# A change to a kernel

A Trainium2 kernel in Tile for eight cores. Each change is traced through the code before it is run; then its result is given, and at the end why.

## The reference

~~~python
import numpy as np
import jax
import jax.numpy as jnp
def _softmax(x, axis=-1):
    return jax.nn.softmax(x, axis=axis)
def _gelu(x):
    return jax.nn.gelu(x, approximate=True)
def _silu(x):
    return jax.nn.silu(x)
def _sigmoid(x):
    return jax.nn.sigmoid(x)
def _layernorm(x, axis=-1, eps=1e-05):
    m = jnp.mean(x, axis=axis, keepdims=True)
    v = jnp.var(x, axis=axis, keepdims=True)
    return (x - m) / jnp.sqrt(v + eps)
def _scatter_add(tgt, idx, src, axis=0):
    return tgt.at[idx].add(src)
def _segment_sum(src, seg, n):
    return jax.ops.segment_sum(src, seg, n)
kernel_name = 'mk_recurrent_d1_jaxref_r8_259761'
def setup_float32(seed: int=0):
    np.random.seed(seed)
    _w = jnp.asarray
    def _L0_attn_setup():
        import jax, jax.numpy as jnp
        import numpy as np
        HID = 256
        H = 16
        KVH = 8
        D = HID // H
        WIN = 128
        KEEP = 0.33
        HOPS = 2
        ALPHA = 0.7
        NEG = -10000.0
        def _build_tls_mask(x):
            B, S, _ = x.shape
            norm = jnp.linalg.norm(x, axis=-1)
            mean = jnp.mean(x, axis=1, keepdims=True)
            mnorm = jnp.linalg.norm(mean, axis=-1)
            div = -jnp.sum(x * mean, axis=-1) / (norm * mnorm + 1e-06)
            score = ALPHA * norm + (1.0 - ALPHA) * div
            k = max(1, int(KEEP * S))
            _, idx = jax.lax.top_k(score, k)
            lm = jnp.zeros((B, S), bool).at[jnp.arange(B)[:, None], idx].set(True)
            for _ in range(HOPS):
                lm = lm | jnp.pad(lm[:, :-1], ((0, 0), (1, 0))) | jnp.pad(lm[:, 1:], ((0, 0), (0, 1)))
            i = jnp.arange(S)[:, None]
            j = jnp.arange(S)[None, :]
            causal = j <= i
            local = i - j < WIN
            mask = causal & (local | lm[:, None, :])
            return mask[:, None]
        key = jax.random.key(0)
        ks = jax.random.split(key, 5)
        B, S = (2, 256)
        s = 0.02
        return {'hidden_states': jax.random.normal(ks[0], (B, S, HID), jnp.float32), 'Wq': jax.random.normal(ks[1], (HID, HID), jnp.float32) * s, 'Wk': jax.random.normal(ks[2], (HID, KVH * D), jnp.float32) * s, 'Wv': jax.random.normal(ks[3], (HID, KVH * D), jnp.float32) * s, 'Wo': jax.random.normal(ks[4], (HID, HID), jnp.float32) * s}
    _L0_attn_in = _L0_attn_setup()
    def _L0_ffn_setup():
        import jax, jax.numpy as jnp
        import numpy as np
        D_MODEL = 256
        D_FF = 1024
        def absmean_quant(w):
            scale = jnp.mean(jnp.abs(w))
            mask = (jnp.abs(w) >= scale * 0.7).astype(w.dtype)
            return jnp.sign(w) * mask
        key = jax.random.key(0)
        k_x, k_w1, k_w2 = jax.random.split(key, 3)
        x = jax.random.normal(k_x, (4, 512, D_MODEL), dtype=jnp.float32)
        w1 = jax.random.normal(k_w1, (D_FF, D_MODEL), dtype=jnp.float32)
        b1 = jnp.zeros((D_FF,), dtype=jnp.float32)
        w2 = jax.random.normal(k_w2, (D_MODEL, D_FF), dtype=jnp.float32)
        b2 = jnp.zeros((D_MODEL,), dtype=jnp.float32)
        return {'x': x, 'w1': w1, 'b1': b1, 'w2': w2, 'b2': b2}
    _L0_ffn_in = _L0_ffn_setup()
    _d = {'L0_attn_hidden_states': _L0_attn_in['hidden_states'], 'L0_attn_Wq': _L0_attn_in['Wq'], 'L0_attn_Wk': _L0_attn_in['Wk'], 'L0_attn_Wv': _L0_attn_in['Wv'], 'L0_attn_Wo': _L0_attn_in['Wo'], 'L0_ffn_w1': _L0_ffn_in['w1'], 'L0_ffn_b1': _L0_ffn_in['b1'], 'L0_ffn_w2': _L0_ffn_in['w2'], 'L0_ffn_b2': _L0_ffn_in['b2']}
    _x0 = _d['L0_attn_hidden_states']
    _d['L0_attn_hidden_states'] = jax.random.normal(jax.random.fold_in(jax.random.key(0), 1), (4, 1024, 256), dtype=_x0.dtype)
    del _x0
    return _d
def reference_float32(L0_attn_hidden_states, L0_attn_Wq, L0_attn_Wk, L0_attn_Wv, L0_attn_Wo, L0_ffn_w1, L0_ffn_b1, L0_ffn_w2, L0_ffn_b2):
    def _L0_attn_ref(hidden_states, Wq, Wk, Wv, Wo):
        import jax, jax.numpy as jnp
        import numpy as np
        HID = 256
        H = 16
        KVH = 8
        D = HID // H
        WIN = 128
        KEEP = 0.33
        HOPS = 2
        ALPHA = 0.7
        NEG = -10000.0
        def _build_tls_mask(x):
            B, S, _ = x.shape
            norm = jnp.linalg.norm(x, axis=-1)
            mean = jnp.mean(x, axis=1, keepdims=True)
            mnorm = jnp.linalg.norm(mean, axis=-1)
            div = -jnp.sum(x * mean, axis=-1) / (norm * mnorm + 1e-06)
            score = ALPHA * norm + (1.0 - ALPHA) * div
            k = max(1, int(KEEP * S))
            _, idx = jax.lax.top_k(score, k)
            lm = jnp.zeros((B, S), bool).at[jnp.arange(B)[:, None], idx].set(True)
            for _ in range(HOPS):
                lm = lm | jnp.pad(lm[:, :-1], ((0, 0), (1, 0))) | jnp.pad(lm[:, 1:], ((0, 0), (0, 1)))
            i = jnp.arange(S)[:, None]
            j = jnp.arange(S)[None, :]
            causal = j <= i
            local = i - j < WIN
            mask = causal & (local | lm[:, None, :])
            return mask[:, None]
        B, S, _ = hidden_states.shape
        q = (hidden_states @ Wq).reshape(B, S, H, D).transpose(0, 2, 1, 3)
        k = (hidden_states @ Wk).reshape(B, S, KVH, D).transpose(0, 2, 1, 3)
        v = (hidden_states @ Wv).reshape(B, S, KVH, D).transpose(0, 2, 1, 3)
        k = jnp.repeat(k, H // KVH, axis=1)
        v = jnp.repeat(v, H // KVH, axis=1)
        mask = _build_tls_mask(hidden_states)
        scale = 1.0 / np.sqrt(D).astype(np.float32)
        scores = jnp.einsum('bhqd,bhkd->bhqk', q, k) * scale
        scores = scores + jnp.where(mask, jnp.float32(0.0), jnp.float32(NEG))
        probs = jax.nn.softmax(scores.astype(jnp.float32), axis=-1).astype(q.dtype)
        out = jnp.einsum('bhqk,bhkd->bhqd', probs, v)
        out = out.transpose(0, 2, 1, 3).reshape(B, S, HID)
        return out @ Wo
    def _L0_ffn_ref(x, w1, b1, w2, b2):
        import jax, jax.numpy as jnp
        import numpy as np
        D_MODEL = 256
        D_FF = 1024
        def absmean_quant(w):
            scale = jnp.mean(jnp.abs(w))
            mask = (jnp.abs(w) >= scale * 0.7).astype(w.dtype)
            return jnp.sign(w) * mask
        w1_q = absmean_quant(w1)
        w2_q = absmean_quant(w2)
        h = jnp.einsum('bsd,fd->bsf', x, w1_q) + b1
        h = jax.nn.gelu(h, approximate=False)
        out = jnp.einsum('bsf,df->bsd', h, w2_q) + b2
        return out
    x = L0_attn_hidden_states
    xn = _layernorm(x, axis=-1)
    s = _L0_attn_ref(xn, L0_attn_Wq, L0_attn_Wk, L0_attn_Wv, L0_attn_Wo)
    g = _silu(_L0_ffn_ref(xn, L0_ffn_w1, L0_ffn_b1, L0_ffn_w2, L0_ffn_b2))
    x = x + s * g
    return x
_drawn_inputs = setup_float32
def setup_float32(seed=0):
    import zlib
    import numpy as np
    out = dict(_drawn_inputs(seed))
    spreads = {'L0_ffn_b1': (0.0, 0.8), 'L0_ffn_b2': (0.0, 0.8)}
    factors = {}
    for name, (base, spread) in spreads.items():
        noise = np.random.default_rng([zlib.crc32(name.encode()), seed]).standard_normal(out[name].shape)
        drawn = base * np.exp(spread * noise) if base else spread * noise
        out[name] = jnp.asarray(drawn.astype(out[name].dtype))
    for name, factor in factors.items():
        out[name] = (out[name] * factor).astype(out[name].dtype)
    return out
def setup_inputs():
    return {k: jnp.asarray(v).astype(jnp.bfloat16) for k, v in setup_float32(0).items()}
def reference(**inputs):
    out = reference_float32(**{k: v.astype(jnp.float32) for k, v in inputs.items()})
    return jax.tree.map(lambda v: v.astype(jnp.bfloat16), out)
~~~

## The kernel

This version passes the check below.

~~~python
import numpy as np
import concourse.bass as bass
import concourse.tile as tile
from concourse import mybir
BF = mybir.dt.bfloat16
F32 = mybir.dt.float32
I32 = mybir.dt.int32
U16 = mybir.dt.uint16
ALU = mybir.AluOpType
ACT = mybir.ActivationFunctionType
BF_NP = mybir.dt.np(BF)
ET = mybir.EngineType
def input_shard_spec():
    return {"L0_attn_hidden_states": (("core_a", "core_b"), None, None)}
def _const_tables():
    tok = (2 * np.arange(64)[None, :] + np.arange(2)[:, None]).reshape(128)
    q = np.arange(64)[None, :]
    masks = np.zeros((2, 128, 2, 64), np.float32)
    for par in range(2):
        diag = tok[:, None] <= (2 * q + par)
        masks[par, :, 0] = diag
        masks[par, :, 1] = ~diag
    i, j = tok[:, None], tok[None, :]
    cst = np.zeros((128, 4, 128), np.float32)
    cst[:, 0] = np.eye(128)
    cst[:, 1] = np.abs(i - j) <= 2
    cst[:, 2] = (j + 128 - i) <= 2
    cst[:, 3] = (i + 128 - j) <= 2
    return masks.astype(BF_NP), cst.astype(BF_NP), np.eye(128, dtype=np.float32)
def kernel(tc, ins, outs):
    nc = tc.nc
    x = ins["L0_attn_hidden_states"]
    Wq, Wk, Wv, Wo = (ins["L0_attn_" + n] for n in ("Wq", "Wk", "Wv", "Wo"))
    w1, b1, w2, b2 = (ins["L0_ffn_" + n] for n in ("w1", "b1", "w2", "b2"))
    out = outs[0]
    V, S, T, G, SY = nc.vector, nc.scalar, nc.tensor, nc.gpsimd, nc.sync
    masks_np, cst_np, eye_np = _const_tables()
    masks_d = nc.inline_tensor(masks_np, name="c_masks")
    cst_d = nc.inline_tensor(cst_np, name="c_cst")
    eye_d = nc.inline_tensor(eye_np, name="c_eye")
    pools = []
    def pool(p):
        pools.append(p)
        return p.__enter__()
    cp = pool(tc.sbuf_pool(name="const", bufs=1))
    wp = pool(tc.sbuf_pool(name="work", bufs=2))
    pp = pool(tc.sbuf_pool(name="probs", bufs=1))
    sc = pool(tc.psum_pool(name="psc", bufs=2))
    av = pool(tc.psum_pool(name="pav", bufs=2))
    ms = pool(tc.psum_pool(name="pms", bufs=2))
    man = tc.manual_schedule(engines={ET.Activation})
    man.__enter__()
    def ct(shape, dt, name):
        return cp.tile(shape, dt, name=name)
    xk = ct([128, 8, 256], BF, "xk")
    xv = x[0].rearrange("(a q h) d -> h q a d", a=8, h=2)
    SY.dma_start(out=xk[0:64, 0:2, :], in_=xv[0, :, 0:2, :])
    S.dma_start(out=xk[64:128, 0:2, :], in_=xv[1, :, 0:2, :])
    cst = ct([128, 4, 128], BF, "cst")
    SY.dma_start(out=cst[:], in_=cst_d[:])
    ident = cst[:, 0, :]
    wq = ct([128, 2, 256], BF, "wq")
    wk = ct([128, 2, 128], BF, "wk")
    wv = ct([128, 2, 128], BF, "wv")
    S.dma_start(out=wk[:], in_=Wk.rearrange("(c p) n -> p c n", p=128))
    SY.dma_start(out=wq[:], in_=Wq.rearrange("(c p) n -> p c n", p=128))
    par_pe = T.partition_id() % 2
    par_sy = SY.partition_id() % 2
    for t0, t1 in ((2, 4), (4, 8)):
        SY.dma_start(out=xk[0:64, t0:t1, :], in_=xv[0, :, t0:t1, :])
        S.dma_start(out=xk[64:128, t0:t1, :], in_=xv[1, :, t0:t1, :])
        if t0 == 2:
            S.dma_start(out=wv[:], in_=Wv.rearrange("(c p) n -> p c n", p=128))
    w1n = ct([128, 8, 256], BF, "w1n")
    w2n = ct([128, 2, 1024], BF, "w2n")
    SY.dma_start(out=w1n[:], in_=w1.rearrange("(c p) d -> p c d", p=128))
    msk = ct([128, 2, 64], BF, "msk")
    SY.dma_start(out=msk[:], in_=masks_d[bass.ds(par_sy, 1)].rearrange("o p a q -> (o p) a q"))
    eye = ct([128, 128], F32, "eye")
    SY.dma_start(out=eye[:], in_=eye_d[:])
    SY.dma_start(out=w2n[:], in_=w2.rearrange("(c p) f -> p c f", p=128))
    b1r = ct([1, 1024], BF, "b1r")
    b2r = ct([1, 256], BF, "b2r")
    SY.dma_start(out=b1r[:], in_=b1[:].unsqueeze(0))
    SY.dma_start(out=b2r[:], in_=b2[:].unsqueeze(0))
    WoP = ct([128, 2, 256], BF, "WoP")
    SY.dma_start(out=WoP[:], in_=Wo.rearrange("(s p) c -> p s c", p=128))
    xo = ct([128, 4, 256], BF, "xo")
    xov = x[0].rearrange("(t m h) d -> h m t d", t=4, h=2)
    SY.dma_start(out=xo[:], in_=xov[bass.ds(par_sy, 1)].rearrange("o m t d -> (o m) t d"))
    warm = ct([128, 1], F32, "warm")
    V.memset(warm[:], 1.0)
    S.activation(warm[:], warm[:], ACT.Sqrt)
    eps = ct([128, 1], F32, "eps")
    V.memset(eps[:], 1e-5)
    ones = ct([128, 128], BF, "ones")
    G.memset(ones[:], 1.0)
    onesf = ct([128, 128], F32, "onesf")
    G.memset(onesf[:], 1.0)
    orow = ct([1, 512], BF, "orow")
    G.memset(orow[:], 1.0)
    WkP = ct([128, 2, 2, 4, 32], BF, "WkP")
    WqP = ct([128, 2, 2, 2, 4, 32], BF, "WqP")
    G.memset(WkP[:], 0.0)
    V.memset(WqP[:], 0.0)
    for c in range(2):
        G.tensor_copy(WkP[:, c, :, :, 0:16], wk[:, c, :].rearrange("p (s j d) -> p s j d", s=2, j=4))
    for c in range(2):
        for s in range(2):
            G.tensor_copy(
                WqP[:, c, s, :, :, 0:16],
                wq[:, c, 128 * s : 128 * s + 128].rearrange("p (j e d) -> p e j d", j=4, e=2),
            )
    KT = [ct([128, 2, 256], BF, f"KT{t}") for t in range(4)]
    QT = [ct([128, 2, 2, 128], BF, f"QT{t}") for t in range(4)]
    Va = [ct([128, 2, 8, 17], BF, f"Va{t}") for t in range(4)]
    Vl = [ct([128, 2, 8, 17], BF, f"Vl{t}") for t in range(4)]
    xn = [ct([128, 2, 256], BF, f"xn{t}") for t in range(4)]
    xT = ct([128, 2, 4, 2, 2, 64], BF, "xT")
    mv = ct([128, 8, 2], F32, "mv")
    rs = ct([128, 8], F32, "rs")
    ve = ct([128, 8], F32, "ve")
    for t in range(4):
        G.memset(Va[t][:, :, :, 16:17], 1.0)
    def rsqrt(y, v, n, iters):
        iv = wp.tile([128, n], I32, name="nr_i", tag=f"nri{n}")
        a = wp.tile([128, n], F32, name="nr_a", tag=f"nra{n}")
        V.tensor_scalar(iv[:], v.bitcast(I32), 1, None, ALU.logical_shift_right)
        V.tensor_scalar(y.bitcast(I32), iv[:], -1.0, 1597463007.0, ALU.mult, ALU.add)
        for _ in range(iters):
            V.tensor_tensor(a[:], y, y, ALU.mult)
            V.scalar_tensor_tensor(a[:], a[:], -0.5, v, ALU.mult, ALU.mult)
            V.scalar_tensor_tensor(y, a[:], 1.5, y, ALU.add, ALU.mult)
    def stats(t):
        st = wp.tile([128, 2, 6], F32, name="st")
        for a in range(2):
            V.bn_stats(st[:, a, :], xk[:, 2 * t + a, :])
            V.bn_aggr(mv[:, 2 * t + a, :], st[:, a, :])
    def rstd0():
        sd = ct([128, 2], F32, "sd0")
        S.activation(sd[:], mv[:, 0:2, 1], ACT.Sqrt, bias=eps[:])
        V.reciprocal(rs[:, 0:2], sd[:])
        V.tensor_scalar(ve[:, 0:2], mv[:, 0:2, 1], 1e-5, None, ALU.add)
    def rstd123(t0, t1):
        sl = slice(2 * t0, 2 * t1)
        V.tensor_scalar(ve[:, sl], mv[:, sl, 1], 1e-5, None, ALU.add)
        rsqrt(rs[:, sl], ve[:, sl], 2 * (t1 - t0), 2)
    def norm(t):
        for a in range(2):
            k = 2 * t + a
            V.tensor_scalar(xn[t][:, a, :], xk[:, k, :], mv[:, k, 0:1], rs[:, k : k + 1], ALU.subtract, ALU.mult)
        pt = ms.tile([128, 2, 256], BF, name="pt", tag="ms")
        for a in range(2):
            for c in range(2):
                T.transpose(pt[:, c, 128 * a : 128 * a + 128], xn[t][:, a, 128 * c : 128 * c + 128], ident)
        V.tensor_copy(xT[:, :, t].rearrange("p c u h q -> p c (u h q)"), pt[:])
    def proj(t):
        pk = ms.tile([128, 2, 256], F32, name="pk", tag="ms")
        for s in range(2):
            for c in range(2):
                T.matmul(
                    pk[:, s, :], WkP[:, c, s].rearrange("p j d -> p (j d)"), xT[:, c, t].rearrange("p u h q -> p (u h q)"),
                    start=(c == 0), stop=(c == 1),
                )
        if t < 1:
            S.copy(KT[t][:], pk[:])
        else:
            V.tensor_copy(KT[t][:], pk[:])
        pq = ms.tile([128, 4, 128], F32, name="pq", tag="ms")
        for se in range(4):
            for c in range(2):
                T.matmul(
                    pq[:, se, :], WqP[:, c, se // 2, se % 2].rearrange("p j d -> p (j d)"),
                    xT[:, c, t, :, bass.ds(par_pe, 1), :].rearrange("p u o q -> p u (o q)"),
                    start=(c == 0), stop=(c == 1),
                )
        V.tensor_copy(QT[t][:].rearrange("p s e q -> p (s e) q"), pq[:])
    def projv(t):
        pv = ms.tile([128, 2, 128], F32, name="pv", tag="ms")
        for a in range(2):
            for c in range(2):
                T.matmul(pv[:, a, :], xT[:, c, t, a].rearrange("p h q -> p (h q)"), wv[:, c, :], start=(c == 0), stop=(c == 1))
        V.tensor_copy(Va[t][:, :, :, 0:16], pv[:].rearrange("p a (g d) -> p a g d", g=8))
    P = {}
    def unit(t, kb, half):
        n = 64 if kb == 2 * t + 1 else 128
        tk, a = kb // 2, kb % 2
        with tc.high_priority():
            ps = sc.tile([128, 2, 512], F32, name="ps", tag="sc")
            for s in range(2):
                for jl in range(2):
                    j = 2 * half + jl
                    T.matmul(
                        ps[:, jl, 2 * n * s : 2 * n * (s + 1)],
                        KT[tk][32 * j : 32 * j + 16, s, 128 * a : 128 * a + 128],
                        QT[t][32 * j : 32 * j + 16, s, :, 128 - n : 128],
                        start=True, stop=True,
                    )
            pr = pp.tile([128, 2, 2, 2, n], BF, name="P", tag=f"P{n}", bufs=24 if n == 128 else 6)
            S.activation(pr[:].rearrange("p j s e q -> p j (s e q)"), ps[:, :, 0 : 4 * n], ACT.Exp, scale=0.25)
        P[t, kb, half] = pr
    lm = ct([128, 8], F32, "lm")
    MK = ct([128, 8, 128], BF, "MK")
    def select_scores():
        pm = ms.tile([128, 2], F32, name="pm", tag="ms")
        for c in range(2):
            for kb in range(8):
                T.matmul(pm[:, c : c + 1], xn[kb // 2][:, kb % 2, 128 * c : 128 * c + 128], ones[:, 0:1], start=(kb == 0), stop=(kb == 7))
        mean = ct([128, 2], F32, "mean")
        V.tensor_scalar(mean[:], pm[:], 1.0 / 1024, None, ALU.mult)
        mhl = ct([128, 2, 2], BF, "mhl")
        V.tensor_copy(mhl[:, :, 0], mean[:])
        V.tensor_tensor(mhl[:, :, 1], mean[:], mhl[:, :, 0], ALU.subtract)
        sq = ct([128, 2], F32, "sq")
        V.tensor_tensor(sq[:], mean[:], mean[:], ALU.mult)
        pd = ms.tile([128, 9, 2], F32, name="pd", tag="ms")
        for kb in range(8):
            for c in range(2):
                T.matmul(pd[:, kb, :], xT[:, c, kb // 2, kb % 2].rearrange("p h q -> p (h q)"), mhl[:, c, :], start=(c == 0), stop=(c == 1))
        T.matmul(pd[:, 8, :], onesf[:], sq[:], start=True, stop=True)
        dot = ct([128, 9], F32, "dot")
        V.tensor_reduce(dot[:], pd[:], axis=mybir.AxisListType.X, op=ALU.add)
        v9 = ct([128, 9], F32, "v9")
        y9 = ct([128, 9], F32, "y9")
        V.tensor_copy(v9[:, 0:8], mv[:, :, 1])
        V.tensor_copy(v9[:, 8:9], dot[:, 8:9])
        V.tensor_scalar(v9[:], v9[:], 1e-30, None, ALU.max)
        rsqrt(y9[:], v9[:], 9, 3)
        V.tensor_tensor(y9[:], y9[:], v9[:], ALU.mult)
        a8 = ct([128, 8], F32, "a8")
        V.tensor_tensor(a8[:], rs[:], rs[:], ALU.mult)
        V.scalar_tensor_tensor(a8[:], a8[:], -0.5, ve[:], ALU.mult, ALU.mult)
        V.scalar_tensor_tensor(a8[:], a8[:], 1.5, rs[:], ALU.add, ALU.mult)
        nrm = ct([128, 8], F32, "nrm")
        V.scalar_tensor_tensor(nrm[:], y9[:, 0:8], 16.0, a8[:], ALU.mult, ALU.mult)
        den = ct([128, 8], F32, "den8")
        V.tensor_scalar(den[:], nrm[:], y9[:, 8:9], 1e-6, ALU.mult, ALU.add)
        V.reciprocal(den[:], den[:])
        V.scalar_tensor_tensor(den[:], den[:], -0.3, dot[:, 0:8], ALU.mult, ALU.mult)
        scr = ct([128, 8], F32, "scr")
        V.scalar_tensor_tensor(scr[:], nrm[:], 0.7, den[:], ALU.mult, ALU.add)
        return scr
    def select_rank(scr):
        row = ct([128, 1024], F32, "row")
        for h in range(2):
            pr = ms.tile([128, 512], F32, name="prw", tag="ms")
            for k in range(4):
                kb = 4 * h + k
                T.matmul(pr[:, 128 * k : 128 * k + 128], scr[:, kb : kb + 1].to_broadcast([128, 128]), eye[:], start=True, stop=True)
            V.tensor_copy(row[:, 512 * h : 512 * h + 512], pr[:])
        C = ct([128, 8, 1024], BF, "C")
        for ib in range(8):
            V.tensor_scalar(C[:, ib, :], row[:], scr[:, ib : ib + 1], None, ALU.is_lt)
        pk = ms.tile([128, 8], F32, name="prk", tag="ms")
        for jb in range(8):
            for ib in range(8):
                T.matmul(pk[:, jb : jb + 1], C[:, ib, 128 * jb : 128 * jb + 128], ones[:, 0:1], start=(ib == 0), stop=(ib == 7))
        l0 = ct([128, 10], BF, "l0")
        G.memset(l0[:], 0.0)
        V.tensor_scalar(l0[:, 1:9], pk[:], 336.5, None, ALU.is_lt)
        pl = ms.tile([128, 8], F32, name="pl", tag="ms")
        for k in range(3):
            T.matmul(pl[:], cst[:, (2, 1, 3)[k], :], l0[:, k : k + 8], start=(k == 0), stop=(k == 2))
        V.tensor_scalar(lm[:], pl[:], 0.5, None, ALU.is_gt)
        for kb in range(8):
            V.tensor_scalar(MK[:, kb, 64:128], msk[:, 1, :], lm[:, kb : kb + 1], None, ALU.max)
        for kb in range(7):
            G.tensor_scalar(
                Vl[kb // 2][:, kb % 2].rearrange("p g d -> p (g d)"), Va[kb // 2][:, kb % 2].rearrange("p g d -> p (g d)"),
                lm[:, kb : kb + 1], 1.0, ALU.mult, ALU.mult,
            )
    def mask(t, kb, half):
        pr = P[t, kb, half]
        v = pr[:].rearrange("p j s e q -> p (j s e) q")
        if kb == 2 * t:
            m = MK[:, kb : kb + 1, :].to_broadcast([128, 8, 128])
        elif kb == 2 * t + 1:
            m = MK[:, 0:1, 0:64].to_broadcast([128, 8, 64])
        elif kb == 2 * t - 1:
            v, m = v[:, :, 0:64], MK[:, kb : kb + 1, 64:128].to_broadcast([128, 8, 64])
        else:
            return
        eng = G if half and t < 3 else V
        eng.tensor_tensor(v, v, m, ALU.mult)
    O = {}
    def attn_kb(t, kb, half):
        fresh = t not in O
        if fresh:
            O[t] = av.tile([128, 16, 17], F32, name="O", tag="O")
        o = O[t]
        tk, a = kb // 2, kb % 2
        pr = P[t, kb, half]
        if kb == 2 * t:
            parts = [(0, 128, 0, Va)]
        elif kb == 2 * t + 1:
            parts = [(64, 128, 0, Va)]
        elif kb == 2 * t - 1:
            parts = [(0, 64, 0, Va), (64, 128, 64, Vl)]
        else:
            parts = [(0, 128, 0, Vl)]
        for s in range(2):
            for jl in range(2):
                for e in range(2):
                    for q0, q1, p0, vv in parts:
                        j = 2 * half + jl
                        T.matmul(
                            o[q0:q1, 8 * s + 2 * j + e, :], pr[:, jl, s, e, p0 : p0 + q1 - q0], vv[tk][:, a, 4 * s + j, :],
                            start=fresh, stop=True, skip_group_check=True,
                        )
                        fresh = False
    def attn_out(t):
        o = O[t]
        R = wp.tile([128, 16], F32, name="R")
        V.reciprocal(R[:], o[:, :, 16])
        On = wp.tile([128, 16, 16], BF, name="On")
        V.tensor_tensor(On[:], o[:, :, 0:16], R[:].unsqueeze(2).to_broadcast([128, 16, 16]), ALU.mult)
        pt = ms.tile([128, 2, 128], BF, name="pot", tag="ms")
        for c in range(2):
            T.transpose(pt[:, c, :], On[:, 8 * c : 8 * c + 8, :].rearrange("p h d -> p (h d)"), ident)
        OT = wp.tile([128, 2, 128], BF, name="OT")
        V.tensor_copy(OT[:], pt[:])
        po = ms.tile([128, 256], F32, name="po", tag="ms")
        for c in range(2):
            T.matmul(po[:], OT[:, c, :], WoP[:, c, :], start=(c == 0), stop=(c == 1))
        return po
    w1T = ct([128, 2, 1024], BF, "w1T")
    w2T = ct([128, 8, 256], BF, "w2T")
    hT = ct([128, 8, 512], BF, "hT")
    Gt = [ct([128, 256], F32, f"G{t}") for t in range(4)]
    def quant(w, n):
        wf = w[:].rearrange("p a b -> p (a b)")
        ab = wp.tile([128, 2048], BF, name="ab", bufs=1)
        V.tensor_scalar(ab[:].bitcast(U16), wf.bitcast(U16), 0x7FFF, None, ALU.bitwise_and)
        ps = ms.tile([128, 1], F32, name="psum_abs", tag="ms")
        for k in range(16):
            T.matmul(ps[:], ab[:, 128 * k : 128 * k + 128], ones[:, 0:1], start=(k == 0), stop=(k == 15))
        sm = ct([128, 1], F32, f"abs{n}")
        V.tensor_copy(sm[:], ps[:])
        pth = ms.tile([128, 1], F32, name="pth", tag="ms")
        T.matmul(pth[:], onesf[:], sm[:], start=True, stop=True)
        th = ct([128, 2], F32, f"th{n}")
        V.tensor_scalar(th[:, 0:1], pth[:], 0.7 / 262144.0, None, ALU.mult)
        V.tensor_scalar(th[:, 1:2], pth[:], -0.7 / 262144.0, None, ALU.mult)
        wa = wp.tile([128, 2048], BF, name="wa", bufs=1)
        wb = wp.tile([128, 2048], BF, name="wb", bufs=1)
        q = ct([128, 2048], BF, f"wq{n}")
        V.tensor_scalar(wa[:], wf, th[:, 0:1], -1.0, ALU.is_ge, ALU.add)
        V.tensor_scalar(wb[:], wf, th[:, 1:2], None, ALU.is_gt)
        for k in range(2):
            sl = slice(1024 * k, 1024 * k + 1024)
            G.tensor_tensor(q[:, sl], wa[:, sl], wb[:, sl], ALU.add)
        return q
    def w1_transpose(q1):
        for h in range(2):
            for c in range(2):
                pt = ms.tile([128, 512], BF, name="pw", tag="ms")
                for k in range(4):
                    fc = 4 * h + k
                    T.transpose(pt[:, 128 * k : 128 * k + 128], q1[:, 256 * fc + 128 * c : 256 * fc + 128 * c + 128], ident)
                V.tensor_copy(w1T[:, c, 512 * h : 512 * h + 512], pt[:])
    def w2_transpose(q2):
        for h in range(4):
            pt = ms.tile([128, 2, 256], BF, name="pw", tag="ms")
            for k in range(2):
                fc = 2 * h + k
                for c in range(2):
                    T.transpose(pt[:, k, 128 * c : 128 * c + 128], q2[:, 1024 * c + 128 * fc : 1024 * c + 128 * fc + 128], ident)
            V.tensor_copy(w2T[:, 2 * h : 2 * h + 2, :], pt[:])
    def ffn1():
        for g in range(4):
            ps = sc.tile([128, 2, 512], F32, name="ps", tag="sc")
            for k in range(2):
                fc = 2 * g + k
                T.matmul(ps[:, k, :], b1r[:, 128 * fc : 128 * fc + 128], orow[:], start=True, stop=False)
            for k in range(2):
                fc = 2 * g + k
                for c in range(2):
                    T.matmul(
                        ps[:, k, :], w1T[:, c, 128 * fc : 128 * fc + 128],
                        xT[:, c, :, :, bass.ds(par_pe, 1), :].rearrange("p t u o q -> p (t u) (o q)"), start=False, stop=(c == 1),
                    )
            S.activation(hT[:, 2 * g : 2 * g + 2, :], ps[:], ACT.Gelu)
    def ffn2(t):
        py = ms.tile([128, 256], F32, name="py", tag="ms")
        T.matmul(py[:], orow[:, 0:128], b2r[:], start=True, stop=False)
        for fc in range(8):
            T.matmul(py[:], hT[:, fc, 128 * t : 128 * t + 128], w2T[:, fc, :], start=False, stop=(fc == 7))
        th = wp.tile([128, 256], F32, name="thy")
        S.activation(th[:], py[:], ACT.Tanh, scale=0.5)
        V.scalar_tensor_tensor(Gt[t][:], th[:], 1.0, py[:], ALU.add, ALU.mult)
    send = [ct([128, 256], BF, f"send{t}") for t in range(4)]
    every = [ct([128, 8, 256], BF, f"every{t}") for t in range(4)]
    ov = out.rearrange("b (t m h) d -> t m b (h d)", t=4, h=2)
    def finish(t, po):
        z = wp.tile([128, 256], F32, name="z")
        V.scalar_tensor_tensor(z[:], po[:], 0.5, Gt[t][:], ALU.mult, ALU.mult)
        V.tensor_tensor(send[t][:], z[:], xo[:, t, :], ALU.add)
        with tc.collective(replica_groups=[list(range(8))], shared_outs=[every[t][:]], sems=1) as cc:
            (recv,) = cc.sems
            inc = cc.remote_dma_broadcast_einops(every[t][:], send[t][:], remote_sem=recv, repeat="R p f -> S p R f")
            cc.wait_inc(recv, inc, acquire=[every[t][:]])
        SY.dma_start(out=ov[t], in_=every[t][:].rearrange("p (b h) d -> p b (h d)", h=2))
    def units(t):
        ks = [2 * t, 2 * t + 1] + ([2 * t - 1] if t else []) + list(range(0, 2 * t - 1))
        return [(t, kb, half) for kb in ks for half in range(2)]
    stats(0)
    rstd0()
    norm(0)
    proj(0)
    for u in units(0):
        unit(*u)
    stats(1)
    rstd123(1, 2)
    norm(1)
    proj(1)
    u1 = units(1)
    for u in u1[:6]:
        unit(*u)
    stats(2)
    stats(3)
    rstd123(2, 4)
    norm(2)
    proj(2)
    for u in u1[6:]:
        unit(*u)
    V.tensor_copy(MK[:, :, 0:64], msk[:, 0:1, :].to_broadcast([128, 8, 64]))
    norm(3)
    q1 = quant(w1n, 1)
    u2 = units(2)
    for u in u2[:6]:
        unit(*u)
    scr = select_scores()
    w1_transpose(q1)
    proj(3)
    for t in range(4):
        projv(t)
    ffn1()
    select_rank(scr)
    for u in u2[6:]:
        unit(*u)
    q2 = quant(w2n, 2)
    w2_transpose(q2)
    u3 = units(3)
    def attention(t, us):
        for u in us:
            mask(*u)
        for u in sorted(us, key=lambda u: u[1]):
            attn_kb(*u)
    attention(0, units(0))
    for u in u3[:6]:
        unit(*u)
    ffn2(0)
    finish(0, attn_out(0))
    attention(1, u1)
    ffn2(1)
    finish(1, attn_out(1))
    for u in u3[6:10]:
        unit(*u)
    ffn2(2)
    ffn2(3)
    attention(2, u2)
    finish(2, attn_out(2))
    for u in u3[10:]:
        unit(*u)
    for u in u3:
        mask(*u)
    for u in u3[6:] + u3[:6]:
        attn_kb(*u)
    finish(3, attn_out(3))
    man.__exit__(None, None, None)
    for p in reversed(pools):
        p.__exit__(None, None, None)
~~~

## The check

Each version is built for the chip and then run in the instruction-level simulator with its race detector on. The run must end, and the outputs must be finite and agree with the reference within bounds. A version can fail by a data race, a semaphore race, a deadlock, NaN or inf, wrong values, a read of memory that it has not written, or a refusal by the build. The simulator fills memory that was never written with NaN and refuses most reads of bytes that still belong to an earlier tile. Tile gives a tile its slot at its first write; tiles of one tag take their slots in the order in which the code first writes them, while other ready work may be reordered; a deadlock over slots is found when the kernel is built.

## Change 1, to the kernel above

~~~diff
--- before.py
+++ after.py
@@ -26,7 +26,10 @@
     cst[:, 1] = np.abs(i - j) <= 2
     cst[:, 2] = (j + 128 - i) <= 2
     cst[:, 3] = (i + 128 - j) <= 2
-    return masks.astype(BF_NP), cst.astype(BF_NP), np.eye(128, dtype=np.float32)
+    eye = np.zeros((128, 132), np.float32)
+    eye[:, :128] = np.eye(128)
+    eye[:, 128:] = (np.arange(128)[:, None] % 64) // 16 == np.arange(4)[None, :]
+    return masks.astype(BF_NP), cst.astype(BF_NP), eye
 def kernel(tc, ins, outs):
     nc = tc.nc
     x = ins["L0_attn_hidden_states"]
@@ -56,71 +59,72 @@
     xv = x[0].rearrange("(a q h) d -> h q a d", a=8, h=2)
     SY.dma_start(out=xk[0:64, 0:2, :], in_=xv[0, :, 0:2, :])
     S.dma_start(out=xk[64:128, 0:2, :], in_=xv[1, :, 0:2, :])
-    cst = ct([128, 4, 128], BF, "cst")
-    SY.dma_start(out=cst[:], in_=cst_d[:])
-    ident = cst[:, 0, :]
     wq = ct([128, 2, 256], BF, "wq")
     wk = ct([128, 2, 128], BF, "wk")
     wv = ct([128, 2, 128], BF, "wv")
     S.dma_start(out=wk[:], in_=Wk.rearrange("(c p) n -> p c n", p=128))
     SY.dma_start(out=wq[:], in_=Wq.rearrange("(c p) n -> p c n", p=128))
+    eps = ct([128, 1], F32, "eps")
+    V.memset(eps[:], 1e-5)
+    warm = ct([128, 1], F32, "warm")
+    S.activation(warm[:], eps[:], ACT.Ln)
+    eye = ct([128, 132], F32, "eye")
+    cst = ct([128, 4, 128], BF, "cst")
+    SY.dma_start(out=cst[:], in_=cst_d[:])
+    SY.dma_start(out=eye[:], in_=eye_d[:])
+    ident = cst[:, 0, :]
     par_pe = T.partition_id() % 2
     par_sy = SY.partition_id() % 2
     for t0, t1 in ((2, 4), (4, 8)):
-        SY.dma_start(out=xk[0:64, t0:t1, :], in_=xv[0, :, t0:t1, :])
-        S.dma_start(out=xk[64:128, t0:t1, :], in_=xv[1, :, t0:t1, :])
-        if t0 == 2:
-            S.dma_start(out=wv[:], in_=Wv.rearrange("(c p) n -> p c n", p=128))
-    w1n = ct([128, 8, 256], BF, "w1n")
-    w2n = ct([128, 2, 1024], BF, "w2n")
-    SY.dma_start(out=w1n[:], in_=w1.rearrange("(c p) d -> p c d", p=128))
+        for h in range(2):
+            SY.dma_start(out=xk[64 * h : 64 * h + 64, t0:t1, :], in_=xv[h, :, t0:t1, :])
+    SY.dma_start(out=wv[:], in_=Wv.rearrange("(c p) n -> p c n", p=128))
+    w1r = ct([128, 2, 1024], BF, "w1r")
+    w2r = ct([128, 8, 256], BF, "w2r")
+    SY.dma_start_transpose(out=w1r[:], in_=w1[:, :])
     msk = ct([128, 2, 64], BF, "msk")
     SY.dma_start(out=msk[:], in_=masks_d[bass.ds(par_sy, 1)].rearrange("o p a q -> (o p) a q"))
-    eye = ct([128, 128], F32, "eye")
-    SY.dma_start(out=eye[:], in_=eye_d[:])
-    SY.dma_start(out=w2n[:], in_=w2.rearrange("(c p) f -> p c f", p=128))
-    b1r = ct([1, 1024], BF, "b1r")
+    SY.dma_start_transpose(out=w2r[:], in_=w2[:, :])
+    b1r = ct([8, 128], BF, "b1r")
     b2r = ct([1, 256], BF, "b2r")
-    SY.dma_start(out=b1r[:], in_=b1[:].unsqueeze(0))
+    SY.dma_start(out=b1r[:], in_=b1.rearrange("(c p) -> c p", p=128))
     SY.dma_start(out=b2r[:], in_=b2[:].unsqueeze(0))
     WoP = ct([128, 2, 256], BF, "WoP")
     SY.dma_start(out=WoP[:], in_=Wo.rearrange("(s p) c -> p s c", p=128))
     xo = ct([128, 4, 256], BF, "xo")
     xov = x[0].rearrange("(t m h) d -> h m t d", t=4, h=2)
     SY.dma_start(out=xo[:], in_=xov[bass.ds(par_sy, 1)].rearrange("o m t d -> (o m) t d"))
-    warm = ct([128, 1], F32, "warm")
-    V.memset(warm[:], 1.0)
-    S.activation(warm[:], warm[:], ACT.Sqrt)
-    eps = ct([128, 1], F32, "eps")
-    V.memset(eps[:], 1e-5)
     ones = ct([128, 128], BF, "ones")
     G.memset(ones[:], 1.0)
     onesf = ct([128, 128], F32, "onesf")
     G.memset(onesf[:], 1.0)
-    orow = ct([1, 512], BF, "orow")
-    G.memset(orow[:], 1.0)
-    WkP = ct([128, 2, 2, 4, 32], BF, "WkP")
-    WqP = ct([128, 2, 2, 2, 4, 32], BF, "WqP")
-    G.memset(WkP[:], 0.0)
-    V.memset(WqP[:], 0.0)
+    zb = ct([128, 512], BF, "zb")
+    V.memset(zb[:], 0.0)
+    pz = ms.tile([128, 512], F32, name="pz", tag="ms")
+    for k in range(9):
+        T.matmul(pz[:], zb[:, 0:128], zb[:], start=True, stop=True)
+    wkp = ct([128, 2, 2, 2, 32], BF, "wkp")
+    wqp = ct([128, 2, 2, 2, 2, 2, 16], BF, "wqp")
     for c in range(2):
-        G.tensor_copy(WkP[:, c, :, :, 0:16], wk[:, c, :].rearrange("p (s j d) -> p s j d", s=2, j=4))
+        G.tensor_copy(wkp[:, c], wk[:, c, :].rearrange("p (w u x) -> p u w x", w=2, u=2))
     for c in range(2):
-        for s in range(2):
-            G.tensor_copy(
-                WqP[:, c, s, :, :, 0:16],
-                wq[:, c, 128 * s : 128 * s + 128].rearrange("p (j e d) -> p e j d", j=4, e=2),
-            )
-    KT = [ct([128, 2, 256], BF, f"KT{t}") for t in range(4)]
-    QT = [ct([128, 2, 2, 128], BF, f"QT{t}") for t in range(4)]
-    Va = [ct([128, 2, 8, 17], BF, f"Va{t}") for t in range(4)]
-    Vl = [ct([128, 2, 8, 17], BF, f"Vl{t}") for t in range(4)]
+        for e in range(2):
+            for u in range(2):
+                G.tensor_copy(
+                    wqp[:, c, e, u],
+                    wq[:, c, :].rearrange("p (w u v e d) -> p e u w v d", w=2, u=2, v=2, e=2)[:, e, u],
+                )
+    KT = [ct([128, 256], BF, f"KT{t}") for t in range(4)]
+    QP = [ct([128, 4, 2, 128], BF, f"QP{t}") for t in range(4)]
+    Va = [ct([128, 2, 8, 32], BF, f"Va{t}") for t in range(4)]
+    Vl = [ct([128, 2, 8, 32], BF, f"Vl{t}") for t in range(4)]
     xn = [ct([128, 2, 256], BF, f"xn{t}") for t in range(4)]
     xT = ct([128, 2, 4, 2, 2, 64], BF, "xT")
     mv = ct([128, 8, 2], F32, "mv")
     rs = ct([128, 8], F32, "rs")
     ve = ct([128, 8], F32, "ve")
     for t in range(4):
+        G.memset(Va[t][:], 0.0)
         G.memset(Va[t][:, :, :, 16:17], 1.0)
     def rsqrt(y, v, n, iters):
         iv = wp.tile([128, n], I32, name="nr_i", tag=f"nri{n}")
@@ -136,15 +140,11 @@
         for a in range(2):
             V.bn_stats(st[:, a, :], xk[:, 2 * t + a, :])
             V.bn_aggr(mv[:, 2 * t + a, :], st[:, a, :])
-    def rstd0():
-        sd = ct([128, 2], F32, "sd0")
-        S.activation(sd[:], mv[:, 0:2, 1], ACT.Sqrt, bias=eps[:])
-        V.reciprocal(rs[:, 0:2], sd[:])
-        V.tensor_scalar(ve[:, 0:2], mv[:, 0:2, 1], 1e-5, None, ALU.add)
-    def rstd123(t0, t1):
+    def rstd(t0, t1):
         sl = slice(2 * t0, 2 * t1)
-        V.tensor_scalar(ve[:, sl], mv[:, sl, 1], 1e-5, None, ALU.add)
-        rsqrt(rs[:, sl], ve[:, sl], 2 * (t1 - t0), 2)
+        ln = ct([128, 2 * (t1 - t0)], F32, f"ln{t0}")
+        S.activation(ln[:], mv[:, sl, 1], ACT.Ln, bias=eps[:])
+        S.activation(rs[:, sl], ln[:], ACT.Exp, scale=-0.5)
     def norm(t):
         for a in range(2):
             k = 2 * t + a
@@ -155,26 +155,29 @@
                 T.transpose(pt[:, c, 128 * a : 128 * a + 128], xn[t][:, a, 128 * c : 128 * c + 128], ident)
         V.tensor_copy(xT[:, :, t].rearrange("p c u h q -> p c (u h q)"), pt[:])
     def proj(t):
-        pk = ms.tile([128, 2, 256], F32, name="pk", tag="ms")
-        for s in range(2):
+        pk = ms.tile([128, 256], F32, name="pk", tag="ms")
+        for c in range(2):
+            T.matmul(
+                pk[:], wkp[:, c].rearrange("p u w x -> p (u w x)"), xT[:, c, t].rearrange("p u h q -> p (u h q)"),
+                start=(c == 0), stop=(c == 1),
+            )
+        pq = ms.tile([128, 2, 128], F32, name="pq", tag="ms")
+        for e in range(2):
             for c in range(2):
                 T.matmul(
-                    pk[:, s, :], WkP[:, c, s].rearrange("p j d -> p (j d)"), xT[:, c, t].rearrange("p u h q -> p (u h q)"),
+                    pq[:, e, :], wqp[:, c, e].rearrange("p u w v d -> p (u w v d)"),
+                    xT[:, c, t, :, bass.ds(par_pe, 1), :].rearrange("p u o q -> p u (o q)"),
                     start=(c == 0), stop=(c == 1),
                 )
         if t < 1:
             S.copy(KT[t][:], pk[:])
         else:
             V.tensor_copy(KT[t][:], pk[:])
-        pq = ms.tile([128, 4, 128], F32, name="pq", tag="ms")
-        for se in range(4):
-            for c in range(2):
-                T.matmul(
-                    pq[:, se, :], WqP[:, c, se // 2, se % 2].rearrange("p j d -> p (j d)"),
-                    xT[:, c, t, :, bass.ds(par_pe, 1), :].rearrange("p u o q -> p u (o q)"),
-                    start=(c == 0), stop=(c == 1),
-                )
-        V.tensor_copy(QT[t][:].rearrange("p s e q -> p (s e) q"), pq[:])
+        qs = wp.tile([128, 256], BF, name="qs")
+        V.tensor_copy(qs[:], pq[:].rearrange("p e q -> p (e q)"))
+        for r in range(4):
+            eng = G if t and r >= 2 else V
+            eng.tensor_scalar(QP[t][:, r].rearrange("p e q -> p (e q)"), qs[:], eye[:, 128 + r : 129 + r], 1.0, ALU.mult, ALU.mult)
     def projv(t):
         pv = ms.tile([128, 2, 128], F32, name="pv", tag="ms")
         for a in range(2):
@@ -182,23 +185,20 @@
                 T.matmul(pv[:, a, :], xT[:, c, t, a].rearrange("p h q -> p (h q)"), wv[:, c, :], start=(c == 0), stop=(c == 1))
         V.tensor_copy(Va[t][:, :, :, 0:16], pv[:].rearrange("p a (g d) -> p a g d", g=8))
     P = {}
-    def unit(t, kb, half):
-        n = 64 if kb == 2 * t + 1 else 128
+    def unit(t, kb, w):
         tk, a = kb // 2, kb % 2
         with tc.high_priority():
             ps = sc.tile([128, 2, 512], F32, name="ps", tag="sc")
-            for s in range(2):
-                for jl in range(2):
-                    j = 2 * half + jl
-                    T.matmul(
-                        ps[:, jl, 2 * n * s : 2 * n * (s + 1)],
-                        KT[tk][32 * j : 32 * j + 16, s, 128 * a : 128 * a + 128],
-                        QT[t][32 * j : 32 * j + 16, s, :, 128 - n : 128],
-                        start=True, stop=True,
-                    )
-            pr = pp.tile([128, 2, 2, 2, n], BF, name="P", tag=f"P{n}", bufs=24 if n == 128 else 6)
-            S.activation(pr[:].rearrange("p j s e q -> p j (s e q)"), ps[:, :, 0 : 4 * n], ACT.Exp, scale=0.25)
-        P[t, kb, half] = pr
+            for u in range(2):
+                rows = slice(64 * u, 64 * u + 64)
+                if kb == 2 * t + 1:
+                    rhs = QP[t][rows, :, :, 64:128].rearrange("p r e q -> p (r e) q")
+                else:
+                    rhs = QP[t][rows, 2 * w : 2 * w + 2].rearrange("p r e q -> p (r e q)")
+                T.matmul(ps[:, u, :], KT[tk][rows, 128 * a : 128 * a + 128], rhs, start=True, stop=True)
+            pr = pp.tile([128, 2, 512], BF, name="P", tag="P", bufs=30)
+            S.activation(pr[:], ps[:], ACT.Exp, scale=0.25)
+        P[t, kb, w] = pr
     lm = ct([128, 8], F32, "lm")
     MK = ct([128, 8, 128], BF, "MK")
     def select_scores():
@@ -246,7 +246,7 @@
             pr = ms.tile([128, 512], F32, name="prw", tag="ms")
             for k in range(4):
                 kb = 4 * h + k
-                T.matmul(pr[:, 128 * k : 128 * k + 128], scr[:, kb : kb + 1].to_broadcast([128, 128]), eye[:], start=True, stop=True)
+                T.matmul(pr[:, 128 * k : 128 * k + 128], scr[:, kb : kb + 1].to_broadcast([128, 128]), eye[:, 0:128], start=True, stop=True)
             V.tensor_copy(row[:, 512 * h : 512 * h + 512], pr[:])
         C = ct([128, 8, 1024], BF, "C")
         for ib in range(8):
@@ -269,64 +269,83 @@
                 Vl[kb // 2][:, kb % 2].rearrange("p g d -> p (g d)"), Va[kb // 2][:, kb % 2].rearrange("p g d -> p (g d)"),
                 lm[:, kb : kb + 1], 1.0, ALU.mult, ALU.mult,
             )
-    def mask(t, kb, half):
-        pr = P[t, kb, half]
-        v = pr[:].rearrange("p j s e q -> p (j s e) q")
+    def mask(t, kb, w):
+        pr = P[t, kb, w]
+        v = pr[:].rearrange("p u (x q) -> p (u x) q", q=64 if kb == 2 * t + 1 else 128)
         if kb == 2 * t:
             m = MK[:, kb : kb + 1, :].to_broadcast([128, 8, 128])
         elif kb == 2 * t + 1:
-            m = MK[:, 0:1, 0:64].to_broadcast([128, 8, 64])
+            m = MK[:, 0:1, 0:64].to_broadcast([128, 16, 64])
         elif kb == 2 * t - 1:
             v, m = v[:, :, 0:64], MK[:, kb : kb + 1, 64:128].to_broadcast([128, 8, 64])
         else:
             return
-        eng = G if half and t < 3 else V
+        eng = G if w and t < 3 else V
         eng.tensor_tensor(v, v, m, ALU.mult)
     O = {}
-    def attn_kb(t, kb, half):
-        fresh = t not in O
-        if fresh:
-            O[t] = av.tile([128, 16, 17], F32, name="O", tag="O")
+    fresh = {}
+    def attn_kb(t, kb, w):
+        if t not in O:
+            O[t] = av.tile([128, 2, 2, 128], F32, name="O", tag="O")
+            fresh[t] = [True] * 4
         o = O[t]
         tk, a = kb // 2, kb % 2
-        pr = P[t, kb, half]
-        if kb == 2 * t:
-            parts = [(0, 128, 0, Va)]
-        elif kb == 2 * t + 1:
-            parts = [(64, 128, 0, Va)]
-        elif kb == 2 * t - 1:
-            parts = [(0, 64, 0, Va), (64, 128, 64, Vl)]
+        pr = P[t, kb, w]
+        if kb == 2 * t + 1:
+            prv = pr[:].rearrange("p u (w v e q) -> p w u v e q", w=2, v=2, e=2)
+            ws, parts = (0, 1), [(64, 128, 0, Va)]
         else:
-            parts = [(0, 128, 0, Vl)]
-        for s in range(2):
-            for jl in range(2):
-                for e in range(2):
-                    for q0, q1, p0, vv in parts:
-                        j = 2 * half + jl
+            prv = pr[:].rearrange("p u (w v e q) -> p w u v e q", w=1, v=2, e=2)
+            ws = (w,)
+            if kb == 2 * t:
+                parts = [(0, 128, 0, Va)]
+            elif kb == 2 * t - 1:
+                parts = [(0, 64, 0, Va), (64, 128, 64, Vl)]
+            else:
+                parts = [(0, 128, 0, Vl)]
+        for iw, ww in enumerate(ws):
+            for q0, q1, p0, vv in parts:
+                for u in range(2):
+                    for v in range(2):
+                        cg = 2 * u + v
                         T.matmul(
-                            o[q0:q1, 8 * s + 2 * j + e, :], pr[:, jl, s, e, p0 : p0 + q1 - q0], vv[tk][:, a, 4 * s + j, :],
-                            start=fresh, stop=True, skip_group_check=True,
+                            o[32 * cg : 32 * cg + 32, ww, :, q0:q1], vv[tk][:, a, 4 * ww + cg, :],
+                            prv[:, iw, u, v, :, p0 : p0 + q1 - q0],
+                            start=fresh[t][cg], stop=True, skip_group_check=True, tile_position=(0, 32 * cg),
                         )
-                        fresh = False
+                        fresh[t][cg] = False
     def attn_out(t):
         o = O[t]
-        R = wp.tile([128, 16], F32, name="R")
-        V.reciprocal(R[:], o[:, :, 16])
-        On = wp.tile([128, 16, 16], BF, name="On")
-        V.tensor_tensor(On[:], o[:, :, 0:16], R[:].unsqueeze(2).to_broadcast([128, 16, 16]), ALU.mult)
-        pt = ms.tile([128, 2, 128], BF, name="pot", tag="ms")
-        for c in range(2):
-            T.transpose(pt[:, c, :], On[:, 8 * c : 8 * c + 8, :].rearrange("p h d -> p (h d)"), ident)
+        ob = wp.tile([128, 2, 2, 128], BF, name="ob")
+        for w in range(2):
+            V.tensor_copy(ob[:, w], o[:, w])
+        pt = ms.tile([128, 2, 2, 4, 32], BF, name="pnt", tag="ms")
+        for w in range(2):
+            for e in range(2):
+                T.transpose(pt[:, w, e].rearrange("p g d -> p (g d)"), ob[:, w, e, :], ident)
+        R = wp.tile([128, 2, 2, 4], F32, name="R")
+        V.reciprocal(R[:], pt[:, :, :, :, 16])
+        On = wp.tile([128, 2, 4, 2, 16], BF, name="On")
+        pt2 = ms.tile([128, 2, 128], BF, name="pot", tag="ms")
+        for w in range(2):
+            V.tensor_tensor(
+                On[:, w], pt[:, w, :, :, 0:16].rearrange("p e g d -> p g e d"),
+                R[:, w].rearrange("p e g -> p g e").unsqueeze(3).to_broadcast([128, 4, 2, 16]), ALU.mult,
+            )
+            T.transpose(pt2[:, w, :], On[:, w].rearrange("p g e d -> p (g e d)"), ident)
         OT = wp.tile([128, 2, 128], BF, name="OT")
-        V.tensor_copy(OT[:], pt[:])
+        V.tensor_copy(OT[:], pt2[:])
         po = ms.tile([128, 256], F32, name="po", tag="ms")
         for c in range(2):
             T.matmul(po[:], OT[:, c, :], WoP[:, c, :], start=(c == 0), stop=(c == 1))
         return po
-    w1T = ct([128, 2, 1024], BF, "w1T")
-    w2T = ct([128, 8, 256], BF, "w2T")
     hT = ct([128, 8, 512], BF, "hT")
     Gt = [ct([128, 256], F32, f"G{t}") for t in range(4)]
+    b1T = ct([128, 8], F32, "b1T")
+    def bias1():
+        pb = ms.tile([128, 8], BF, name="pb", tag="ms")
+        T.transpose(pb[:], b1r[:], cst[0:8, 0, 0:8])
+        V.tensor_copy(b1T[:], pb[:])
     def quant(w, n):
         wf = w[:].rearrange("p a b -> p (a b)")
         ab = wp.tile([128, 2048], BF, name="ab", bufs=1)
@@ -343,48 +362,30 @@
         V.tensor_scalar(th[:, 1:2], pth[:], -0.7 / 262144.0, None, ALU.mult)
         wa = wp.tile([128, 2048], BF, name="wa", bufs=1)
         wb = wp.tile([128, 2048], BF, name="wb", bufs=1)
-        q = ct([128, 2048], BF, f"wq{n}")
+        q = ct(list(w.shape), BF, f"wq{n}")
         V.tensor_scalar(wa[:], wf, th[:, 0:1], -1.0, ALU.is_ge, ALU.add)
         V.tensor_scalar(wb[:], wf, th[:, 1:2], None, ALU.is_gt)
         for k in range(2):
             sl = slice(1024 * k, 1024 * k + 1024)
-            G.tensor_tensor(q[:, sl], wa[:, sl], wb[:, sl], ALU.add)
+            G.tensor_tensor(q[:].rearrange("p a b -> p (a b)")[:, sl], wa[:, sl], wb[:, sl], ALU.add)
         return q
-    def w1_transpose(q1):
-        for h in range(2):
-            for c in range(2):
-                pt = ms.tile([128, 512], BF, name="pw", tag="ms")
-                for k in range(4):
-                    fc = 4 * h + k
-                    T.transpose(pt[:, 128 * k : 128 * k + 128], q1[:, 256 * fc + 128 * c : 256 * fc + 128 * c + 128], ident)
-                V.tensor_copy(w1T[:, c, 512 * h : 512 * h + 512], pt[:])
-    def w2_transpose(q2):
-        for h in range(4):
-            pt = ms.tile([128, 2, 256], BF, name="pw", tag="ms")
-            for k in range(2):
-                fc = 2 * h + k
-                for c in range(2):
-                    T.transpose(pt[:, k, 128 * c : 128 * c + 128], q2[:, 1024 * c + 128 * fc : 1024 * c + 128 * fc + 128], ident)
-            V.tensor_copy(w2T[:, 2 * h : 2 * h + 2, :], pt[:])
-    def ffn1():
+    def ffn1(w1T):
         for g in range(4):
             ps = sc.tile([128, 2, 512], F32, name="ps", tag="sc")
-            for k in range(2):
-                fc = 2 * g + k
-                T.matmul(ps[:, k, :], b1r[:, 128 * fc : 128 * fc + 128], orow[:], start=True, stop=False)
             for k in range(2):
                 fc = 2 * g + k
                 for c in range(2):
                     T.matmul(
                         ps[:, k, :], w1T[:, c, 128 * fc : 128 * fc + 128],
-                        xT[:, c, :, :, bass.ds(par_pe, 1), :].rearrange("p t u o q -> p (t u) (o q)"), start=False, stop=(c == 1),
+                        xT[:, c, :, :, bass.ds(par_pe, 1), :].rearrange("p t u o q -> p (t u) (o q)"), start=(c == 0), stop=(c == 1),
                     )
-            S.activation(hT[:, 2 * g : 2 * g + 2, :], ps[:], ACT.Gelu)
+            for k in range(2):
+                S.activation(hT[:, 2 * g + k, :], ps[:, k, :], ACT.Gelu, bias=b1T[:, 2 * g + k : 2 * g + k + 1])
     def ffn2(t):
         py = ms.tile([128, 256], F32, name="py", tag="ms")
-        T.matmul(py[:], orow[:, 0:128], b2r[:], start=True, stop=False)
+        T.matmul(py[:], ones[0:1, :], b2r[:], start=True, stop=False)
         for fc in range(8):
-            T.matmul(py[:], hT[:, fc, 128 * t : 128 * t + 128], w2T[:, fc, :], start=False, stop=(fc == 7))
+            T.matmul(py[:], hT[:, fc, 128 * t : 128 * t + 128], q2[:, fc, :], start=False, stop=(fc == 7))
         th = wp.tile([128, 256], F32, name="thy")
         S.activation(th[:], py[:], ACT.Tanh, scale=0.5)
         V.scalar_tensor_tensor(Gt[t][:], th[:], 1.0, py[:], ALU.add, ALU.mult)
@@ -401,71 +402,64 @@
             cc.wait_inc(recv, inc, acquire=[every[t][:]])
         SY.dma_start(out=ov[t], in_=every[t][:].rearrange("p (b h) d -> p b (h d)", h=2))
     def units(t):
-        ks = [2 * t, 2 * t + 1] + ([2 * t - 1] if t else []) + list(range(0, 2 * t - 1))
-        return [(t, kb, half) for kb in ks for half in range(2)]
-    stats(0)
-    rstd0()
-    norm(0)
-    proj(0)
-    for u in units(0):
-        unit(*u)
-    stats(1)
-    rstd123(1, 2)
-    norm(1)
-    proj(1)
-    u1 = units(1)
-    for u in u1[:6]:
-        unit(*u)
-    stats(2)
-    stats(3)
-    rstd123(2, 4)
-    norm(2)
-    proj(2)
-    for u in u1[6:]:
-        unit(*u)
-    V.tensor_copy(MK[:, :, 0:64], msk[:, 0:1, :].to_broadcast([128, 8, 64]))
-    norm(3)
-    q1 = quant(w1n, 1)
-    u2 = units(2)
-    for u in u2[:6]:
-        unit(*u)
-    scr = select_scores()
-    w1_transpose(q1)
-    proj(3)
-    for t in range(4):
-        projv(t)
-    ffn1()
-    select_rank(scr)
-    for u in u2[6:]:
-        unit(*u)
-    q2 = quant(w2n, 2)
-    w2_transpose(q2)
-    u3 = units(3)
+        us = [(t, 2 * t, 0), (t, 2 * t, 1), (t, 2 * t + 1, 0)]
+        return us + [(t, kb, w) for kb in range(2 * t - 1, -1, -1) for w in range(2)]
     def attention(t, us):
         for u in us:
             mask(*u)
-        for u in sorted(us, key=lambda u: u[1]):
+        for u in us:
             attn_kb(*u)
-    attention(0, units(0))
-    for u in u3[:6]:
+    with tc.high_priority():
+        stats(0)
+        rstd(0, 1)
+        norm(0)
+        proj(0)
+    stats(1)
+    stats(2)
+    stats(3)
+    u0, u1, u2, u3 = (units(t) for t in range(4))
+    for u in u0:
+        unit(*u)
+    rstd(1, 4)
+    norm(1)
+    proj(1)
+    norm(2)
+    norm(3)
+    for u in u1:
+        unit(*u)
+    proj(2)
+    q1 = quant(w1r, 1)
+    bias1()
+    for u in u2[:4]:
+        unit(*u)
+    V.tensor_scalar(ve[:], mv[:, :, 1], 1e-5, None, ALU.add)
+    scr = select_scores()
+    proj(3)
+    ffn1(q1)
+    for u in u2[4:]:
+        unit(*u)
+    for t in range(4):
+        projv(t)
+    select_rank(scr)
+    V.tensor_copy(MK[:, :, 0:64], msk[:, 0:1, :].to_broadcast([128, 8, 64]))
+    q2 = quant(w2r, 2)
+    for u in u3[:5]:
         unit(*u)
     ffn2(0)
+    attention(0, u0)
     finish(0, attn_out(0))
     attention(1, u1)
     ffn2(1)
     finish(1, attn_out(1))
-    for u in u3[6:10]:
+    for u in u3[5:9]:
         unit(*u)
     ffn2(2)
     ffn2(3)
     attention(2, u2)
     finish(2, attn_out(2))
-    for u in u3[10:]:
-        unit(*u)
-    for u in u3:
-        mask(*u)
-    for u in u3[6:] + u3[:6]:
-        attn_kb(*u)
+    for u in u3[9:]:
+        unit(*u)
+    attention(3, u3)
     finish(3, attn_out(3))
     man.__exit__(None, None, None)
     for p in reversed(pools):
~~~

### Trace

**Step 1. Hunks in order.**
- `_const_tables`: `eye` becomes [128,132]; four extra columns mark `(p % 64)//16 == r`.
- Load section: `cst` and `eye` move; `w1r`/`w2r` are filled by `SY.dma_start_transpose`; `b1r` is [8,128]; `orow` goes; `eps` moves up and `warm` takes Ln.
- New `zb`, and `pz` in tag "ms", written nine times.
- `wkp`, `wqp`, `KT` [128,256], `QP` [128,4,2,128], `Va`/`Vl` 32 wide.
- `rstd` by Ln and Exp; the `ve` write moves.
- `proj`, `unit`, `mask`, `attn_kb`, `attn_out` regrouped; tag "P" gets 30 slots; `O` is [128,2,2,128].
- `bias1`, `quant`, `ffn1`, `ffn2`: weights stay in the transposed layout.
- Main order rewritten.

**Step 2. Projection columns.** A K column is 16g+d with g=4w+2u+v. `"p (w u x) -> p u w x"` puts it on partition 64u+32w+16v+d. A Q column is 16h+d with h=8w+4u+2v+e; indexing `[:, e, u]` leaves (w,v,d), so `wqp[:, c, e]` flattened gives the same partition. The mask gives (p%64)//16 = 2w+v = r. Example: p=112 is u=1,w=1,v=1 and r=3. `QP[:, r]` therefore keeps only the rows of its own head, and a contraction over 64 rows yields one head's score. The layouts agree.

**Step 3. Unit shapes.** For kb=2t, w=1, the rhs is `QP[t][rows, 2:4]`: 2·2·128 = 512 columns, exactly one bank in `ps[:, u, :]`. For kb=2t+1 it is 4·2·64 = 512. Could the row tiles at 0 and 64 collide in PSUM? u=0 writes bank 0 of the tile and u=1 bank 1, so the different-row-tile hazard on one bank does not arise. All 1024 elements are written before `S.activation(pr[:], ps[:], ...)` reads them.

**Step 4. PSUM budget.** "sc" 2×4 KiB is four banks. `O` is 2·2·128·4 = 2048 B, one bank, times two. "ms" has two. The largest "ms" tiles (`pz`, `prw`) are 2 KiB; `pnt` is 512 bf16, 1 KiB. Eight banks in total, which fits.

**Step 5. Accumulation in O.** Does the per-quadrant start flag lose a group? For t=0 the first call is (0,0,0): cg=0..3 each issue with `start=True` on `o[32cg:32cg+32, 0, :, 0:128]`. The Trainium skill's PSUM page says such a matmul clears the whole bank's bits on the quadrants it writes. Each quadrant gets exactly one, and it is that quadrant's first. Then (0,0,1) lands on ww=1 with bits clear and overwrites; (0,1,0) adds on q 64:128 of both ww. For t=3, (3,6,0) plays the same part, and (3,0,1) is the last, adding only. All columns of all 32 rows are written, since `Va` holds 32 columns: 16 values, one 1.0, fifteen zeros. Same-bank instructions on TensorE keep queue order, so a non-start cannot overtake. The flag is sound.

**Step 6. P indexing and masks.** For w=1 the tile holds r=2,3, that is v=0,1, and `prv` with w=1 reads (v,e,q). For kb=2t+1, (w,v,e,64) matches r=2w+v. `vv[tk][:, a, 4*ww+cg, :]` with cg=2u+v is g. In `mask`, u stride 512 equals 4·128 or 8·64, so (u x) merges to 8 or 16, matching the broadcasts. `MK[:, :, 0:64]` is now written after `select_rank`, but before the first `attention(0, u0)`; closed by that order. `Vl` for block 7 is never written; the largest block read through `Vl` is 5, for t=3.

**Step 7. attn_out.** The copy brings all of `o` into `ob`. Four transposes give pt[q,w,e,cg,d]. `R` reads element 16, the row sum, always positive because the diagonal key is allowed. `On` is (g,e,d) per w, so column 128w+32cg+16e+d is head 8w+2cg+e, which matches `WoP` rows. Each multiply has one PSUM input. The skill's pairwise rule for 2-byte transposes holds: 128 contiguous columns. Numerators and denominators round to bf16, about 0.4% each at most, comparable with the output dtype's own rounding.

**Step 8. Slot cycles.** Units number 3+7+11+15 = 36. Written before any attention: 3+7+11+5 = 26; after attention 1, four more make 30. The 31st, `u3[9]`, needs a released slot; the readers of `u0` stand in `attention(0, u0)` earlier, and those need nothing from later Activation work. In "ms", `proj` holds `pk` and `pq` together, two slots; both drain without a third. `attn_out` holds `pnt` and `pot`; `po` needs one of them released, and `pnt` is released at the w=1 multiply, before `po`. `pz` has no reader and ends with its ninth matmul. "sc" order (u2[:4], four `ffn1`, u2[4:]) agrees with Activation's written order. `ffn1` needs `q1`, `b1T` and all `xT`, all traced before it. No cycle.

**Step 9. Statistics.** `ln0` [128,2] and `ln1` [128,6] have distinct names; `eps` is memset before `warm` and both biases. `ve` is written in full before `select_scores`, its only reader. The Newton step on `rs` squares a relative error near 1e-5, so ranking scores keep fp32 quality.

**Step 10. FFN.** `w1r[p,c,f]` must be w1[f,128c+p], and `w2r[p,fc,d]` must be w2[d,128fc+p]. The reads `w1T[:, c, 128*fc:...]` and `q2[:, fc, :]` want exactly that. Whether the call splits the transposed rows into (c p) is not printed; the natural partition tiling gives it. The DMA page's constraints hold: 2-byte dtype, SBUF destination, HWDGE from SY, dimensions multiples of 16. Both transposes share one queue, so there is a single stream; Tile serializes transposes against remote-DMA sends. `absmean` is order independent. `bias1` transposes [8,128] with an 8×8 identity into an even count of 8; `b1T[:, fc]` is b1[128fc+p], fp32 per partition. `ones[0:1, :]` replaces the 128 ones of `orow`.

**Step 11. Space.** P grows from 54 to 60 KiB, QP over QT by 4, Va/Vl by 3.75, zb, qs and ob by 4; removed are w1T/w2T 8, KT 2, small rows about 4. Net growth is about 4 KiB; a rough sum of all tiles is near 190 KiB against 208 usable.

**Step 12. Weighing.** Layouts, flags, slots and ordering all close. The riskiest new access is `SY.dma_start_transpose` into a three-dimensional tile, whose output order is closed only by the consuming lines `w1T[:, c, 128*fc:...]` and `q2[:, fc, :]` fitting the natural order. A refusal or misorder there would be the first fault, followed by bf16 rounding in `attn_out`. The forecast is a pass.

Verdict before the run: it passes the check (chance of passing: 82 in 100).

### Result

The version passed the check.

## Why change 1 passed

A near version gave wrong values:

~~~text
AssertionError: relative error 2.509245e-01 > 2e-2
assert 0.2509244547995127 < 0.02
~~~

From that version to this one:

~~~diff
--- before.py
+++ after.py
@@ -439,8 +439,8 @@
     for u in u2[4:]:
         unit(*u)
+    for t in range(4):
+        projv(t)
     select_rank(scr)
     V.tensor_copy(MK[:, :, 0:64], msk[:, 0:1, :].to_broadcast([128, 8, 64]))
-    for t in range(4):
-        projv(t)
     q2 = quant(w2r, 2)
     for u in u3[:5]:
~~~

What the near version breaks is where `projv` stands relative to `select_rank`. `projv` writes `Va[t][:, :, :, 0:16]`, and `select_rank` ends by scaling `Va` by `lm` into `Vl` for `kb in range(7)`. Tile derives its dependencies from the order in which the code issues accesses. This decides the case: a read written before a write keeps the older bytes, with no race.

This version writes `for t in range(4): projv(t)` immediately before `select_rank(scr)`, so `Vl` copies finished values.

The near version differs only in calling `projv` after `select_rank`. `Va` then still holds `G.memset(Va[t][:], 0.0)` plus the ones in column 16. `Vl` becomes zero values with `lm` in the sum column. Selected keys read through `Vl` still count in the denominator, as in the passing version, but add nothing above it; `t` = 0 reads no `Vl`. That is finite and ordered, which fits "relative error 2.509245e-01 > 2e-2" with no read error or NaN.

The kernel before change 1 was protected by calling `projv` before `ffn1()` and `select_rank(scr)`. There only column 16 of `Va` was set beforehand, so the same slip would read unwritten memory (not run).

On a chip. No chip run of this version is shown, and a pass in the simulator leaves that open.

The trace in hindsight. The forecast rested on step 8, which recounts correctly: 3+7+11+15 = 36 units, 26 before any attention, 30 before `u3[9]`, and on the layouts of steps 2, 6 and 7. The trace missed the deciding order: step 1 left `projv` at "Main order rewritten", and step 6 checked which `Vl` blocks are read but not when `Va` is filled before the copy. Step 10 guessed the transposed row order of `dma_start_transpose`; the pass settles that for the simulator and shows that the bf16 rounding of step 7 stays within the bound. It does not isolate the ranking precision estimated in step 9.

To carry over. When calls are reordered in a Tile kernel, check for each derived copy, such as `Vl` from `Va`, that the full source write is issued before it; an earlier zero fill turns a late write into finite wrong values.
